# A change to a kernel

A Trainium2 kernel in raw Bass. Each change is traced through the code before it is run; then its result is given, and at the end why.

## The inputs

From the reference program:

~~~python
kernel_name = 'mk_adj_seq_d4_adj_r2_72b908'
~~~

The reference program's inputs, by name, type and shape:

~~~text
x: float32 [32, 256, 256]
adj: int32 [32, 256, 256]
L0_gnn_ln1_g: float32 [256]
L0_gnn_ln1_b: float32 [256]
L0_gnn_ln2_g: float32 [256]
L0_gnn_ln2_b: float32 [256]
L0_gnn_wq: float32 [256, 256]
L0_gnn_bq: float32 [256]
L0_gnn_wk: float32 [256, 256]
L0_gnn_bk: float32 [256]
L0_gnn_wv: float32 [256, 256]
L0_gnn_bv: float32 [256]
L0_gnn_wo: float32 [256, 256]
L0_gnn_bo: float32 [256]
L0_gnn_w1: float32 [256, 1024]
L0_gnn_b1: float32 [1024]
L0_gnn_w2: float32 [1024, 256]
L0_gnn_b2: float32 [256]
L1_gnn_Wq: float32 [256, 256]
L1_gnn_bq: float32 [256]
L1_gnn_Wk: float32 [256, 256]
L1_gnn_bk: float32 [256]
L1_gnn_Wv: float32 [256, 256]
L1_gnn_bv: float32 [256]
L1_gnn_Wo: float32 [256, 256]
L1_gnn_bo: float32 [256]
L1_gnn_gamma: float32 [256]
L1_gnn_beta: float32 [256]
L2_gnn_Wq: float32 [256, 256]
L2_gnn_Wk: float32 [256, 256]
L2_gnn_Wv: float32 [256, 256]
L2_gnn_Wo: float32 [256, 256]
L2_gnn_bo: float32 [256]
L2_gnn_gamma: float32 [256]
L2_gnn_beta: float32 [256]
L3_gnn_Wd: float32 [256, 1024]
L3_gnn_bd: float32 [256]
L3_gnn_Wri: float32 [256, 256]
L3_gnn_bri: float32 [256]
L3_gnn_Wrh: float32 [256, 256]
L3_gnn_brh: float32 [256]
L3_gnn_Wzi: float32 [256, 256]
L3_gnn_bzi: float32 [256]
L3_gnn_Wzh: float32 [256, 256]
L3_gnn_bzh: float32 [256]
L3_gnn_Wni: float32 [256, 256]
L3_gnn_bni: float32 [256]
L3_gnn_Wnh: float32 [256, 256]
L3_gnn_bnh: float32 [256]
L3_gnn_gamma: float32 [256]
L3_gnn_beta: float32 [256]
~~~

## The kernel

This version passes the check below. Parts that the changes do not touch are left out, as marked.

~~~python
from contextlib import ExitStack
import numpy as np
import concourse.bass as bass
from concourse import mybir
F32 = mybir.dt.float32
F32R = mybir.dt.float32r
I32 = mybir.dt.int32
ALU = mybir.AluOpType
ACT = mybir.ActivationFunctionType
P = 128
D = 256
DC = D // P
RT = D // P
W = RT * D
H = 8
HD = D // H
HPC = P // HD
FF = 4 * D
UPS = FF // P // 2
LABELS = 4
SLOTS = 3
CW = 2
BIG = 1e38
QSCALE = float(1.0 / np.sqrt(HD))
LN_EPS = 1e-5
AGG_EPS = 1e-8
GROUPS = [["q0", "k0", "v0", "o0"], ["w1"], ["w2"], ["q1", "k1", "v1", "o1"],
          ["wd"], ["ri", "rh", "zi", "zh"], ["ni", "nh"], ["q2T", "k2T", "v2T", "o2"]]
WIDE = {"w1": 8, "w2": 8, "wd": 8}
NBLOCK = 0
WAT = {}
# ... lines 32 to 37 left out
SCALED = [0, 1, 3, 6, 7]
COLS = ["ln1_g", "ln1_b", "ln2_g", "ln2_b", "bq0", "bk0", "bv0", "bq1", "bk1", "bv1",
        "bd", "bri", "brh", "bzi", "bzh", "bni", "bnh", "b1"]
CAT = {n: DC * j for j, n in enumerate(COLS)}
NCOL = DC * (len(COLS) - 1) + FF // P
ROWV = ["bo0", "b2", "bo1", "bo2", "g1", "be1", "g2", "be2", "g3", "be3"]
RAT = {n: j for j, n in enumerate(ROWV)}
BAT = {"q0": 0, "k0": 2, "v0": 4, "q1": 6, "r": 8, "z": 10, "nh": 12, "b1": 14}
def attention(s, a):
    steps = []
    for t in range(H + 3):
        if t < H:
            steps.append(("score", s, a, t))
        if 2 <= t <= H + 1:
            steps.append(("turn_p", s, a, t - 2))
        if t >= 3:
            steps.append(("pv", s, a, t - 3))
    return steps + [("heads", s, a)]
def before(s):
    return [("stats", s, "in"), "*", "*", ("norm", s, "in"), ("prep", s), ("residual", s, "in"), "*",
            ("turn", s, "in"), "*", "*", ("qk", s, 0), ("v", s, 0)]
def middle(s):
    out = [("turn", s, "heads"), "*", "back", "*", ("proj", s, "o0"), "stats", "*", ("residual", s, "mid"),
           ("stats", s, "mid")]
    out += ["*"] * 3 + [("norm", s, "mid")] + ["*"] * 4 + [("turn", s, "norm"), "rest"] + ["*"] * 7
    for j in range(UPS + 2):
        if j < UPS:
            out.append(("up", s, j))
        if j >= 2:
            out.append(("down", s, j - 2))
    return out + [("mlp_sum", s), ("keeps", s)] + ["*"] * 2 + [("turn", s, "sum"), ("residual", s, "x2")] + ["*"] * 6 + [
        ("qk", s, 1), ("v", s, 1)]
def late(s, nxt):
    out = [("turn", s, "heads"), "*", ("turn_adj", s), "back", "*", ("proj", s, "o1"), "stats", "*",
           ("stats", s, "l1"), ("centre", s, "l1")]
    out += ["*"] * 3 + [("norm", s, "l1"), ("residual", s, "l1"), "*"]
    out += [("turn", s, "norm"), "rest"] + ["*"] * 2 + [("a2", s), ("masks", s)] + ["*"] * 2 + [("score2", s)]
    if nxt:
        out += [("load_adj", s, 1), ("prep", s)]
    out += [("count", s)] + ["*"] * 3 + [("turn_p2", s)] + ["*"] + [("z2", s), "*", ("turn", s, "z2"), "*", "*"]
    out += [("proj", s, "vo2"), ("spread", s, 0), ("spread", s, 1)]
    if nxt:
        out += [("load_x", s, 1)]
    out += [("stats", s, "l2"), ("centre", s, "l2")] + ["*"] * 3
    out += [("norm", s, "l2"), ("hidden", s), "*", ("turn", s, "norm"), "*"]
    out += [("agg", s, 0), ("agg", s, 1), ("agg_low", s, 0), ("agg_low", s, 1)]
    out += [("gates_hid", s, "r"), ("wd", s, 0), ("agg", s, 2)]
    if nxt:
        out += [("stats", s, "in")]
    out += [("wd", s, 1), ("agg", s, 3), ("agg_low", s, 2), ("wd", s, 2), ("agg_low", s, 3)]
    if nxt:
        out += [("norm", s, "in")]
    out += [("wd", s, 3), ("relu", s), ("gates_hid", s, "zn")]
    if nxt:
        out += [("turn", s, "in"), "*", "*"]
    out += [("gates_out", s), ("gates", s)]
    if nxt:
        out += [("qk", s, 0), ("v", s, 0), ("residual", s, "in")]
    return out
def after(s, lin):
    last = {"back": [("turn_back", s)], "stats": [("stats", s, "fin")],
            "rest": [("centre", s, "fin"), ("norm", s, "fin"), ("store", s)]}
    return [step for one in lin for step in (last[one] if one in last else [one])]
def first(lin):
    return [step for step in lin if step not in ("back", "stats", "rest")]
def slot(att, lin):
    att, out = list(att), []
    for step in lin:
        if step != "*":
            out.append(step)
        elif att:
            out.append(att.pop(0))
    return out + att
PROLOGUE = ([("load_adj", 0, 0), ("load_x", 0, 0), ("load_adj", 1, 0), ("load_x", 1, 0)] + slot([], before(0))
            + slot(attention(0, 0), before(1)) + slot(attention(1, 0), first(middle(0)))
            + slot(attention(0, 1), first(middle(1))))
BODY = (slot(attention(1, 1), first(late(0, True))) + slot(attention(0, 0), after(0, late(1, True)))
        + slot(attention(1, 0), after(1, middle(0))) + slot(attention(0, 1), first(middle(1))))
EPILOGUE = (slot(attention(1, 1), first(late(0, False))) + slot([], after(0, late(1, False)))
            + after(1, ["back", "stats", "rest"]))
class Tally:
    def __init__(self, loops):
        self.loops, self.i, self.base, self.rate, self.here = loops, None, {}, {}, {}
        for step in BODY:
            self.rate[step[0]] = self.rate.get(step[0], 0) + 1
            self.rate[step[:2]] = self.rate.get(step[:2], 0) + 1
    def enter(self, step):
        for key in (step[0], step[:2]):
            self.here[key] = self.here.get(key, 0) + 1
    def loop_begins(self, i):
        self.base, self.here, self.i = self.here, {}, i
    def loop_ends(self):
        self.i = None
        keys = set(self.rate) | set(self.base)
        self.here = {k: self.base.get(k, 0) + self.loops * self.rate.get(k, 0) for k in keys}
        self.base = {}
    def recent(self, key):
        return bool(self.here.get(key))
    def value(self, key, per, less):
        n = per * (self.base.get(key, 0) + self.here.get(key, 0)) - less
        if self.i is None or not self.rate.get(key):
            return n
        return self.i * (per * self.rate[key]) + n
def build(nc, x, adj, weights, cols, rows, out):
# ... lines 142 to 145 left out
    with ExitStack() as ctx:
        def sb(name, shape, dt=F32):
            return ctx.enter_context(nc.sbuf_tensor(name, shape, dt))
        def sem(name):
            return ctx.enter_context(nc.semaphore(name))
        WH = sb("WH", [P, NBLOCK, D], F32R)
        WL = sb("WL", [P, NBLOCK, D], F32R)
# ... lines 153 to 160 left out
        ones_r = sb("ones_r", [P, CW], F32R)
# ... lines 162 to 164 left out
        res = sb("res", [P, 2, RT, D])
# ... lines 166 to 171 left out
        V = sb("V", [P, 2, RT, D])
        keep = sb("keep", [P, 2, RT])
        tTh = sb("tTh", [P, 2, DC, D], F32R)
        tTl = sb("tTl", [P, 2, DC, D], F32R)
        hf = sb("hf", [P, 2, W])
# ... lines 177 to 179 left out
        rcnt = sb("rcnt", [P, LABELS * RT])
# ... lines 181 to 186 left out
        S = sb("S", [P, SLOTS, RT, D])
        PT = sb("PT", [P, 2, DC, D])
# ... lines 189 to 191 left out
        bank = ctx.enter_context(nc.psum_tensor("bank", [P, 8, W], F32))
        def halved(b):
            return bank[:, b, :].rearrange("p (c n) -> p c n", c=2)
        def flat(ap):
            return ap.rearrange("p a b -> p (a b)")
        def f32(ap):
            return ap.bitcast(F32)
# ... lines 199 to 202 left out
        mask = [[qh[:, s, :, :], ql[:, s, :, :], tTh[:, 1, :, :], tTl[:, 1, :, :]] for s in range(2)]
# ... lines 204 to 207 left out
        def wt(half, name, c, lo, hi):
            n = FF // D if name == "w1" else 1
            a = WAT[name] + c * n
            return half[:, a:a + n, :].rearrange("p b d -> p (b d)")[:, lo:hi]
        def col(name, c=0):
            return colv[:, CAT[name] + c:CAT[name] + c + 1]
        def bcol(name, c=0):
            return bias[:, BAT[name] + c:BAT[name] + c + 1]
        def row(name):
            return rowv[:, RAT[name], :]
# ... lines 218 to 232 left out
        cent_ok = sem("cent_ok")
        norm_ok = sem("norm_ok")
        res_ok = sem("res_ok")
        turn_mm = sem("turn_mm")
        turn_hi, turn_lo = sem("turn_hi"), sem("turn_lo")
# ... lines 238 to 260 left out
        cnt_mm, cnt_eps, rc_ok, rcol_ok = sem("cnt_mm"), sem("cnt_eps"), sem("rc_ok"), sem("rcol_ok")
        spread_mm, spread_ok = sem("spread_mm"), sem("spread_ok")
        agg_mm, agg_ok, agg_hi, agg_lo = sem("agg_mm"), sem("agg_ok"), sem("agg_hi"), sem("agg_lo")
# ... lines 264 to 267 left out
        gate_act = sem("gate_act")
        pre_ok = sem("pre_ok")
        cand_ok = sem("cand_ok")
        mix_ok = sem("mix_ok")
        back_mm = sem("back_mm")
        block = ctx.enter_context(nc.Block())
        def walk(e, tally, ops):
            def run(steps):
                for step in steps:
                    tally.enter(step)
                    if step[0] in ops:
                        ops[step[0]](*step[1:])
            run(PROLOGUE)
            with e.Fori(0, loops) as i:
                tally.loop_begins(i)
                run(BODY)
            tally.loop_ends()
            run(EPILOGUE)
        def waiter(e, tally):
            def wait(s, key, per=1, less=0, alone=False):
                ins = e.wait_ge(s, tally.value(key, per, less))
                if alone:
                    ins.then_inc(waited, 1)
            return wait
        def group_span(j):
            return WAT[GROUPS[j][0]], sum(WIDE.get(n, DC) for n in GROUPS[j])
        @block.sync
        def _(e):
            t = Tally(loops)
            wait = waiter(e, t)
            e.dma_start(colv[:, :], cols).then_inc(s_vecs, 16)
            e.dma_start(rowv[:, :, :], rows).then_inc(s_vecs, 16)
            at = 0
            for j, names in enumerate(GROUPS):
                n = sum(WIDE.get(m, DC) for m in names) * D
                if j >= 1:
                    e.wait_ge(s_wlo, j)
                e.dma_start(stage[:, 0:n], weights[:, at:at + n]).then_inc(s_staged, 16)
                at += n
            def load_adj(s, ahead):
                g = s if t.i is None else t.i * 2 + (2 * ahead + s)
                if ahead:
                    wait(adjT_mm, "turn_adj", alone=True)
                e.dma_start(adjb[:, s, :, :], adj_v[bass.ds(g, 1), :, :, :].rearrange("a p r d -> (a p) r d")).then_inc(adj_in[s], 16)
            def load_x(s, ahead):
                g = s if t.i is None else t.i * 2 + (2 * ahead + s)
                if ahead:
                    wait(turn_hi, "turn", alone=True)
                    wait(res_ok, "residual", alone=True)
                    wait(spread_mm, "spread", alone=True)
                e.dma_start(xin[:, s, :, :], x_v[bass.ds(g, 1), :, :, :].rearrange("a p r d -> (a p) r d")).then_inc(x_in[s], 16)
            def store(s):
                g = 2 * loops + s if t.i is None else t.i * 2 + s
                wait(norm_ok, "norm", 2, alone=True)
                e.dma_start(out_v[bass.ds(g, 1), :, :, :].rearrange("a p r d -> (a p) r d"), y[:, s, :, :]).then_inc(stored[s], 16)
            walk(e, t, {"load_adj": load_adj, "load_x": load_x, "store": store})
            for s in range(2):
                wait(stored[s], ("store", s), 16)
        @block.gpsimd
        def _(e):
# ... lines 328 to 336 left out
            e.wait_ge(s_rowfix, 2)
            def stats(s, which):
                wait(var_ok, "stats")
                e.tensor_tensor(rstd[:, s, :], rstd[:, s, :], power[:, :], ALU.pow).then_inc(rstd_ok, 1)
            def prep(s):
                f, n0, n1 = flat(adjf[s]), nb[:, s, 0, :], nb[:, s, 1, :]
                if t.i is not None:
                    wait(mask_ok, "masks", LABELS)
                    wait(score2_max, "score2", 2)
                wait(adj_in[s], ("load_adj", s), 16, alone=True)
                e.tensor_copy(f, flat(adjb[:, s, :, :])).then_inc(mask_bias, 1)
                wait(mask_bias, "prep", 4, 3, alone=True)
                e.tensor_scalar(n0, f, -0.1, 1.0, ALU.mult, ALU.mult).then_inc(prep_step, 1)
                e.tensor_scalar(n1, f, 0.0, BIG, ALU.is_le, ALU.mult).then_inc(prep_step, 1)
                wait(prep_step, "prep", 3, 1)
                e.tensor_tensor(n0, n0, f, ALU.mult).then_inc(prep_step, 1)
                wait(prep_step, "prep", 3)
                e.tensor_tensor(n0, n0, n1, ALU.add).then_inc(mask_bias, 1)
                wait(mask_bias, "prep", 4, 2, alone=True)
                e.tensor_scalar(n1, f, 0.0, BIG, ALU.is_equal, ALU.mult).then_inc(mask_bias, 2)
            def residual(s, which):
                src, name = {"in": (xin, "bo0"), "mid": (y, "b2"), "x2": (y, "bo1"), "l1": (nx, "bo2")}[which]
                if which == "in":
                    wait(x_in[s], ("load_x", s), 16)
                    if t.i is not None:
                        wait(mix_ok, "gates", 4)
                elif which == "mid":
                    wait(proj_ok, "proj")
                elif which == "x2":
                    wait(sum_ok, "mlp_sum")
                else:
                    wait(norm_ok, "norm", 2)
                for r in range(RT):
                    op = e.tensor_tensor(res[:, s, r, :], src[:, s, r, :], row(name), ALU.add)
                op.then_inc(res_ok, 1)
            def high(slot, done):
                e.tensor_scalar(hh[:, slot, :], hf[:, slot, :], 1.0, 0.0, ALU.mult, ALU.add).then_inc(done, 1)
            def up(s, j):
                if j >= 2:
                    wait(down_mm, "down", 1, -1)
                wait(up_act, "up", 2, alone=True)
                high(j % 2, up_hi)
            def hidden(s):
                wait(norm_ok, "norm", 2, alone=True)
                e.tensor_scalar(flat(hidh[s]), flat(nx[:, s, :, :]), 1.0, 0.0, ALU.mult, ALU.add).then_inc(hid_hi, 1)
            def agg(s, d):
                if d >= 2:
                    wait(wd_mm, "wd")
                wait(agg_ok, "agg", alone=True)
                high(d % 2, agg_hi)
            def relu(s):
                wait(relu_ok, "relu", 2, alone=True)
                high(0, relu_hi)
            walk(e, t, {"prep": prep, "stats": stats, "residual": residual, "up": up, "hidden": hidden, "agg": agg,
                        "relu": relu})
        @block.scalar
        def _(e):
            t = Tally(loops)
            wait = waiter(e, t)
            for j in range(len(GROUPS) - 1):
                a, n = group_span(j)
                e.wait_ge(s_staged, 16 * (j + 1))
                if j in SCALED:
                    e.wait_ge(s_scaled, SCALED.index(j) + 1)
                e.activation(flat(WH[:, a:a + n, :]), stage[:, 0:n * D], ACT.Copy).then_inc(s_whi, 1)
            for j, name in enumerate(("qk2", "vo2")):
                e.wait_ge(s_prod, j + 1)
                e.activation(flat(WH[:, WAT[name]:WAT[name] + DC, :]), bank[:, 4 + j, :], ACT.Copy).then_inc(s_whi, 1)
            def copy(dst, src, done):
                e.activation(dst, src, ACT.Copy).then_inc(done, 1)
            def turn(s, src):
                wait(turn_mm, "turn")
                copy(flat(tTh[:, int(src == "in"), :, :]), bank[:, 4, :], turn_hi)
            def qk(s, a):
                for n, (dst, b) in enumerate(((qh, 5), (kh, 6))):
                    wait(qk_mm, "qk", 2, 1 - n)
                    for m in range(DC):
                        bc = bcol("q%d" % a, m) if n == 0 else (bcol("k0", m) if a == 0 else col("bk1", m))
                        e.activation(dst[:, s, m, :], halved(b)[:, m, :], ACT.Identity, bias=bc).then_inc(qk_hi, 1)
            def v(s, a):
                wait(v_mm, "v")
                copy(flat(V[:, s, :, :]), bank[:, 7, :], v_ok)
            def score(s, a, h):
                for r in range(RT):
                    wait(score_max, "score", 2, 1 - r)
                    e.activation(S[:, h % SLOTS, r, :], S[:, h % SLOTS, r, :], ACT.Exp, bias=nmax[:, h % SLOTS, r:r + 1],
                                 scale=-1.0, accum_out=rsum[:, r, h:h + 1]).then_inc(prob_ok, 1)
            def turn_p(s, a, h):
                wait(turn_p_mm, "turn_p")
                if h >= 2:
                    wait(pv_mm, "pv")
                copy(flat(PT[:, h % 2, :, :]), bank[:, 2, :], turn_p_ok)
            def up(s, j):
                wait(up_mm, "up")
                if j >= 2:
                    wait(up_lo, "up", 1, 2)
                for f in range(2):
                    e.activation(hf[:, j % 2, f * D:f * D + D], halved(6 + j % 2)[:, f, :], ACT.Gelu,
                                 bias=bcol("b1", 2 * j + f)).then_inc(up_act, 1)
            def mlp_sum(s):
                e.activation(spare[:, :], power[:, 0:1], ACT.Exp).then_inc(table_in, 1)
            def a2(s):
                wait(a2_mm, "a2")
                copy(flat(kh[:, s, :, :]), bank[:, 5, :], a2_hi)
            def score2(s):
                for r in range(RT):
                    wait(score2_max, "score2", 2, 1 - r)
                    e.activation(hf[:, 0, r * D:r * D + D], hf[:, 0, r * D:r * D + D], ACT.Exp, bias=nmax2[:, r:r + 1],
                                 scale=-1.0, accum_out=rsum2[:, r:r + 1]).then_inc(prob2_ok, 1)
            def turn_p2(s):
                wait(turn_p2_mm, "turn_p2")
                copy(hf[:, 1, :], bank[:, 7, :], turn_p2_ok)
            def turn_adj(s):
                wait(adjT_mm, "turn_adj")
                copy(flat(adjT[s]), bank[:, 7, :], adjT_ok)
            def spread(s, p):
                wait(spread_mm, "spread")
                copy(flat(rc[:, 2 * p:2 * p + 2, :]), bank[:, 6 + p, :], spread_ok)
            def relu(s):
                wait(wd_mm, "wd")
                for m in range(DC):
                    e.activation(hf[:, 0, m * D:m * D + D], halved(4)[:, m, :], ACT.Relu, bias=col("bd", m)).then_inc(relu_ok, 1)
            def gates(s):
                wait(hid_mm, "gates_out")
                for m in range(DC):
                    e.activation(res[:, s, m, :], halved(7)[:, m, :], ACT.Identity, bias=bcol("nh", m)).then_inc(gate_act, 1)
                for less, b, name, dst in ((2, 5, "r", hf[:, 1, :]), (1, 6, "z", hf[:, 0, :])):
                    wait(out_mm, "gates_out", 3, less)
                    for m in range(DC):
                        e.activation(dst[:, m * D:m * D + D], halved(b)[:, m, :], ACT.Tanh, bias=bcol(name, m),
                                     scale=0.5).then_inc(gate_act, 1)
                wait(pre_ok, "gates", 2)
                for m in range(DC):
                    e.activation(res[:, s, m, :], hf[:, 1, m * D:m * D + D], ACT.Tanh, bias=col("bni", m)).then_inc(cand_ok, 1)
            walk(e, t, {"turn": turn, "qk": qk, "v": v, "score": score, "turn_p": turn_p, "up": up, "mlp_sum": mlp_sum, "a2": a2,
                        "score2": score2, "turn_p2": turn_p2, "turn_adj": turn_adj, "spread": spread, "relu": relu,
                        "gates": gates})
        @block.vector
        def _(e):
# ... lines 476 to 487 left out
            def spread(src, n):
                for c in range(DC):
                    tsc(vb[:, c, :], ones[:, :], src(c), None, ALU.mult).then_inc(s_vb, 1)
            def scale(lo, n, by, const):
                part = stage[:, lo:lo + n]
                if by is None:
                    return tsc(part, part, const, None, ALU.mult)
                return tsc(part, part, by, const, ALU.mult, ALU.mult)
            def split_low(j, a, n, src):
                e.wait_ge(s_whi, j + 1)
                tt(flat(WL[:, a:a + n, :]), src, f32(flat(WH[:, a:a + n, :])), ALU.subtract).then_inc(s_wlo, 1)
            for j in range(len(GROUPS)):
# ... lines 500 to 526 left out
                elif j == 6:
                    scale(DC * D, DC * D, None, 0.5).then_inc(s_scaled, 1)
                elif j == 7:
                    scale(0, DC * D, None, -1.0 / float(np.sqrt(D))).then_inc(s_scaled, 1)
                if j < len(GROUPS) - 1:
                    a, n = group_span(j)
# ... lines 533 to 535 left out
            def source(s, which):
                return halved(6) if which == "fin" else (xin if which == "in" else y)[:, s, :, :]
            def keeps(s):
                wait(mask_bias, "prep", 4)
                e.tensor_reduce(keep[:, s, :], nbias[s][1], mybir.AxisListType.X, ALU.min).then_inc(keep_ok, 1)
                wait(keep_ok, "keeps", 2, 1)
                tsc(keep[:, s, :], keep[:, s, :], 1.0, None, ALU.is_lt).then_inc(keep_ok, 1)
            def stats(s, which):
                src = source(s, which)
                if which == "in":
                    wait(x_in[s], ("load_x", s), 16)
                elif which == "fin":
                    wait(back_mm, "turn_back")
                else:
                    wait(proj_ok, "proj")
                for r in range(RT):
                    e.bn_stats(st[:, r, :], src[:, r, :]).then_inc(stat_ok, 1)
                for r in range(RT):
                    wait(stat_ok, "stats", 2, 1 - r, alone=True)
                    e.bn_aggr(mv[:, s, r, :], st[:, r, :]).then_inc(mean_ok, 1)
                wait(mean_ok, "stats", 2)
                tsc(rstd[:, s, :], mv[:, s, :, 1], LN_EPS, None, ALU.add).then_inc(var_ok, 1)
            def gains(which):
                n = {"l1": "1", "l2": "2", "fin": "3"}[which]
                return row("g" + n), row("be" + n)
            def centre(s, which):
                src, dst = source(s, which), (y if which == "fin" else nx)
                for r in range(RT):
                    wait(mean_ok, "stats", 2, 1 - r)
                    stt(dst[:, s, r, :], src[:, r, :], mv[:, s, r, 0:1], gains(which)[0], ALU.subtract, ALU.mult).then_inc(cent_ok, 1)
            def norm(s, which):
                wait(rstd_ok, "stats")
                for r in range(RT):
                    if which in ("in", "mid"):
                        tsc(nx[:, s, r, :], source(s, which)[:, r, :], mv[:, s, r, 0:1], rstd[:, s, r:r + 1],
                            ALU.subtract, ALU.mult).then_inc(norm_ok, 1)
                    else:
                        dst = (y if which == "fin" else nx)[:, s, r, :]
                        wait(cent_ok, "centre", 2, 1 - r)
                        stt(dst, dst, rstd[:, s, r:r + 1], gains(which)[1], ALU.mult, ALU.add).then_inc(norm_ok, 1)
            def turn(s, src):
                wait(turn_hi, "turn")
                w = int(src == "in")
                tt(flat(tTl[:, w, :, :]), bank[:, 4, :], f32(flat(tTh[:, w, :, :])), ALU.subtract).then_inc(turn_lo, 1)
            def qk(s, a):
                for n, (hi, lo, b) in enumerate(((qh, ql, 5), (kh, kl, 6))):
                    wait(qk_hi, "qk", 4, 2 - 2 * n)
                    for m in range(DC):
                        bc = bcol("q%d" % a, m) if n == 0 else (bcol("k0", m) if a == 0 else col("bk1", m))
                        stt(lo[:, s, m, :], halved(b)[:, m, :], bc, f32(hi[:, s, m, :]), ALU.add, ALU.subtract).then_inc(qk_lo, 1)
            def score(s, a, h):
                if h >= SLOTS:
                    wait(turn_p_mm, "turn_p")
                if h == 0:
                    wait(mask_bias, "prep", 4)
                wait(score_mm, "score", alone=True)
                for r in range(RT):
                    e.tensor_tensor_reduce(S[:, h % SLOTS, r, :], halved(h % 2)[:, r, :], nbias[s][a][:, r, :], 1.0, 3.3e38,
                                           ALU.add, ALU.min, nmax[:, h % SLOTS, r:r + 1]).then_inc(score_max, 1)
            def heads(s, a):
                wait(pv_mm, "pv")
                e.reciprocal(flat(rec[:, :, :]), flat(rsum[:, :, :])).then_inc(rec_ok, 1)
                wait(rec_ok, "heads")
                tt(flat(nx[:, s, :, :]).rearrange("p (n e) -> p n e", e=HD),
                   bank[:, 3, :].rearrange("p (n e) -> p n e", e=HD),
                   flat(rec[:, :, :]).unsqueeze(2).to_broadcast([P, RT * H, HD]), ALU.mult).then_inc(heads_ok, 1)
            def proj(s, name):
                if name == "o0" and t.i is not None:
                    wait(stored[s], ("store", s), 16)
                wait(proj_mm, "proj")
                wait(res_ok, "residual")
                tt(flat(y[:, s, :, :]), bank[:, 5, :], flat(res[:, s, :, :]), ALU.add).then_inc(proj_ok, 1)
            def low(slot, done):
                tt(hl[:, slot, :], hf[:, slot, :], f32(hh[:, slot, :]), ALU.subtract).then_inc(done, 1)
            def up(s, j):
                wait(up_hi, "up")
                low(j % 2, up_lo)
            def agg_low(s, d):
                wait(agg_hi, "agg", 1, 1 - d % 2)
                low(d % 2, agg_lo)
            def mlp_sum(s):
                wait(down_mm, "down")
                wait(res_ok, "residual")
                tt(flat(y[:, s, :, :]), bank[:, 5, :], flat(res[:, s, :, :]), ALU.add).then_inc(sum_ok, 1)
            def a2(s):
                wait(a2_hi, "a2")
                tt(flat(kl[:, s, :, :]), bank[:, 5, :], f32(flat(kh[:, s, :, :])), ALU.subtract).then_inc(a2_lo, 1)
            def score2(s):
                wait(score2_mm, "score2", alone=True)
                for r in range(RT):
                    e.tensor_tensor_reduce(hf[:, 0, r * D:r * D + D], halved(6)[:, r, :], nbias[s][1][:, r, :],
                                           keep[:, s, r:r + 1], 3.3e38, ALU.add, ALU.min, nmax2[:, r:r + 1]).then_inc(score2_max, 1)
            def z2(s):
                wait(z2_mm, "z2")
                e.reciprocal(rec2[:, :], rsum2[:, :]).then_inc(rec2_ok, 1)
                wait(rec2_ok, "z2")
                for r in range(RT):
                    tsc(y[:, s, r, :], halved(5)[:, r, :], rec2[:, r:r + 1], None, ALU.mult).then_inc(z2_ok, 1)
            def hidden(s):
                wait(hid_hi, "hidden")
                tt(flat(hidl[s]), flat(nx[:, s, :, :]), f32(flat(hidh[s])), ALU.subtract).then_inc(hid_lo, 1)
            def masks(s):
                wait(adjT_ok, "turn_adj")
                for l in range(LABELS):
                    tsc(flat(mask[s][l]), flat(adjT[s]), float(l + 1), None, ALU.is_equal).then_inc(mask_ok, 1)
            def count(s):
                wait(cnt_mm, "count")
                tsc(rcnt[:, :], bank[:, 4, 0:LABELS * RT * CW:CW], AGG_EPS, None, ALU.add).then_inc(cnt_eps, 1)
                wait(cnt_eps, "count")
                e.reciprocal(rcnt[:, :], rcnt[:, :]).then_inc(rc_ok, 1)
                wait(rc_ok, "count")
                for n in range(LABELS * RT):
                    ins = tsc(rspread[s][n // 4][:, n % 4, :], ones[:, :], rcnt[:, n:n + 1], None, ALU.mult)
                ins.then_inc(rcol_ok, 1)
            def agg(s, d):
                wait(agg_mm, "agg")
                wait(spread_ok, "spread")
                if d >= 2:
                    wait(agg_lo, "agg_low", 1, 1 - d % 2)
                tt(hf[:, d % 2, :].rearrange("p (c m) -> p c m", c=DC), halved(6 + d % 2),
                   rc[:, d, :].unsqueeze(1).to_broadcast([P, DC, D]), ALU.mult).then_inc(agg_ok, 1)
            def relu(s):
                wait(relu_hi, "relu")
                low(0, relu_lo)
            def gates(s):
                r, z, n = hf[:, 1, :], hf[:, 0, :], flat(res[:, s, :, :])
                wait(gate_act, "gates", 6, 2)
                stt(r, r, 1.0, n, ALU.add, ALU.mult).then_inc(pre_ok, 1)
                wait(pre_ok, "gates", 2, 1)
                wait(out_mm, "gates_out", 3)
                tt(r, bank[:, 4, :], r, ALU.add).then_inc(pre_ok, 1)
                wait(cand_ok, "gates", 2)
                tt(r, f32(flat(tTh[:, 0, :, :])), n, ALU.subtract).then_inc(mix_ok, 1)
                wait(mix_ok, "gates", 4, 3)
                tt(r, r, f32(flat(tTl[:, 0, :, :])), ALU.add).then_inc(mix_ok, 1)
                wait(mix_ok, "gates", 4, 2)
                stt(r, z, 1.0, r, ALU.add, ALU.mult).then_inc(mix_ok, 1)
                wait(mix_ok, "gates", 4, 1)
                stt(flat(y[:, s, :, :]), r, 0.5, n, ALU.mult, ALU.add).then_inc(mix_ok, 1)
            walk(e, t, {"keeps": keeps, "stats": stats, "centre": centre, "norm": norm, "turn": turn, "qk": qk,
                        "score": score, "heads": heads, "proj": proj, "mlp_sum": mlp_sum, "a2": a2, "score2": score2,
                        "z2": z2, "hidden": hidden, "masks": masks, "count": count, "agg": agg, "relu": relu,
                        "up": up, "agg_low": agg_low, "gates": gates})
        @block.tensor
        def _(e):
            t = Tally(loops)
            wait = waiter(e, t)
            def mm3(dst, left, right, first=True, last=True, shared=False):
                (lh, ll), (rh, rl) = left, right
                e.matmul(dst, lh, rh, start=first, stop=False, skip_group_check=shared)
                e.matmul(dst, lh, rl, start=False, stop=False, skip_group_check=shared)
                return e.matmul(dst, ll, rh, start=False, stop=last, skip_group_check=shared)
            def w2(name, c, lo, n):
                return wt(WH, name, c, lo, lo + n), wt(WL, name, c, lo, lo + n)
            def tT(c, lo=0, n=D, new=0):
                return tTh[:, new, c, lo:lo + n], tTl[:, new, c, lo:lo + n]
            def by_feature(b, name, m, first=True, last=True, shared=False, new=0):
                for c in range(DC):
                    ins = mm3(halved(b)[:, m, :], w2(name, c, m * P, P), tT(c, new=new), first and c == 0,
                              last and c == DC - 1, shared)
                return ins
            def by_row(b, name, new=0):
                for r in range(RT):
                    for c in range(DC):
                        ins = mm3(halved(b)[:, r, :], tT(c, r * P, P, new), w2(name, c, 0, D), c == 0, c == DC - 1)
                return ins
            def staged(block, c, lo, n, width=D):
                a = block * D + c * width + lo
                return stage[:, a:a + n]
# ... lines 705 to 730 left out
                for m in range(DC):
                    for c in range(DC):
                        ins = e.matmul(halved(4 + n)[:, m, :], staged(2 * DC * n, c, m * P, P), staged(2 * DC * n + DC, c, 0, D),
                                       start=c == 0, stop=c == DC - 1)
                ins.then_inc(s_prod, 1)
            e.wait_ge(s_wlo, len(GROUPS) + 1)
            e.wait_ge(s_ident, 1)
            def turn(s, src):
                rows = y if src in ("sum", "z2") else nx
                if src == "heads":
                    wait(heads_ok, "heads")
                    if t.recent("gates"):
                        wait(mix_ok, "gates", 4, 2)
                elif src in ("norm", "in"):
                    wait(norm_ok, "norm", 2)
                elif src == "sum":
                    wait(sum_ok, "mlp_sum")
                else:
                    wait(z2_ok, "z2", 2)
                if src == "in" and t.i is not None:
                    wait(relu_ok, "relu", 2)
                for c in range(DC):
                    for r in range(RT):
                        ins = e.transpose(halved(4)[:, c, r * P:r * P + P], rows[:, s, r, c * P:c * P + P], ident[:, :])
                ins.then_inc(turn_mm, 1)
            def qk(s, a):
                wait(turn_lo, "turn")
                if a == 0 and t.i is not None:
                    wait(gate_act, "gates", 6)
                for b, name in ((5, "q%d" % a), (6, "k%d" % a)):
                    for m in range(DC):
                        ins = by_feature(b, name, m, new=int(a == 0))
                    ins.then_inc(qk_mm, 1)
            def v(s, a):
                by_row(7, "v%d" % a, int(a == 0)).then_inc(v_mm, 1)
            def score(s, a, h):
                c, p = h // HPC, h % HPC * HD
                if h == 0:
                    wait(qk_lo, "qk", 4)
                if h >= 2:
                    wait(score_max, "score", 2, 4)
                for r in range(RT):
                    ins = mm3(halved(h % 2)[:, r, :],
                              (qh[p:p + HD, s, c, r * P:r * P + P], ql[p:p + HD, s, c, r * P:r * P + P]),
                              (kh[p:p + HD, s, c, :], kl[p:p + HD, s, c, :]))
                ins.then_inc(score_mm, 1)
            def turn_p(s, a, h):
                wait(prob_ok, "score", 2, 2 * (min(h + 2, H - 1) - h))
                if h >= 1:
                    wait(turn_p_ok, "turn_p", 1, 1)
                for k in range(DC):
                    for r in range(RT):
                        ins = e.transpose(halved(2)[:, k, r * P:r * P + P], S[:, h % SLOTS, r, k * P:k * P + P], ident[:, :])
                ins.then_inc(turn_p_mm, 1)
            def pv(s, a, h):
                if h == 0:
                    wait(v_ok, "v")
                wait(turn_p_ok, "turn_p", 1, 1 if h + 1 < H else 0)
                for r in range(RT):
                    for k in range(DC):
                        ins = e.matmul(halved(3)[:, r, h * HD:h * HD + HD], PT[:, h % 2, k, r * P:r * P + P],
                                       V[:, s, k, h * HD:h * HD + HD], start=k == 0, stop=k == DC - 1)
                ins.then_inc(pv_mm, 1)
            def proj(s, name):
                wait(turn_lo, "turn")
                by_row(5, name).then_inc(proj_mm, 1)
            def up(s, j):
                wait(turn_lo, "turn")
                if j >= 2:
                    wait(up_act, "up", 2, 4)
                for f in range(2):
                    for c in range(DC):
                        ins = mm3(halved(6 + j % 2)[:, f, :], w2("w1", c, (2 * j + f) * P, P), tT(c), c == 0, c == DC - 1)
                ins.then_inc(up_mm, 1)
            def down(s, j):
                wait(up_lo, "up", 1, min(j + 2, UPS - 1) - j)
                for f in range(2):
                    for r in range(RT):
                        at = f * D + r * P
                        ins = mm3(halved(5)[:, r, :], (hh[:, j % 2, at:at + P], hl[:, j % 2, at:at + P]),
                                  w2("w2", 2 * j + f, 0, D), (j, f, r) == (0, 0, 0), (j, f) == (UPS - 1, 1), True)
                ins.then_inc(down_mm, 1)
            def a2(s):
                wait(turn_lo, "turn")
                for m in range(DC):
                    ins = by_feature(5, "qk2", m)
                ins.then_inc(a2_mm, 1)
            def score2(s):
                wait(a2_lo, "a2")
                for r in range(RT):
                    for c in range(DC):
                        ins = mm3(halved(6)[:, r, :], (kh[:, s, c, r * P:r * P + P], kl[:, s, c, r * P:r * P + P]), tT(c),
                                  c == 0, c == DC - 1)
                ins.then_inc(score2_mm, 1)
            def turn_p2(s):
                wait(prob2_ok, "score2", 2)
                for k in range(DC):
                    for r in range(RT):
                        ins = e.transpose(halved(7)[:, k, r * P:r * P + P], hf[:, 0, r * D + k * P:r * D + k * P + P], ident[:, :])
                ins.then_inc(turn_p2_mm, 1)
            def z2(s):
                wait(turn_p2_ok, "turn_p2")
                for r in range(RT):
                    for k in range(DC):
                        ins = e.matmul(halved(5)[:, r, :], hf[:, 1, k * D + r * P:k * D + r * P + P], nx[:, s, k, :],
                                       start=k == 0, stop=k == DC - 1)
                ins.then_inc(z2_mm, 1)
            def turn_adj(s):
                wait(v_ok, "v")
                if t.recent("gates"):
                    wait(gate_act, "gates", 6)
                for k in range(DC):
                    for r in range(RT):
                        ins = e.transpose(halved(7)[:, k, r * P:r * P + P], adjf[s][:, r, k * P:k * P + P], ident[:, :])
                ins.then_inc(adjT_mm, 1)
            def count(s):
                wait(mask_ok, "masks", LABELS)
                for l in range(LABELS):
                    for r in range(RT):
                        at = (l * RT + r) * CW
                        for k in range(DC):
                            ins = e.matmul(bank[:, 4, at:at + CW], mask[s][l][:, k, r * P:r * P + P], ones_r[:, :],
                                           start=k == 0, stop=k == DC - 1)
                ins.then_inc(cnt_mm, 1)
            def spread(s, p):
                wait(rcol_ok, "count")
                for n in range(2 * RT):
                    ins = e.transpose(bank[:, 6 + p, n * P:n * P + P], rspread[s][p][:, n, :], ident[:, :])
                ins.then_inc(spread_mm, 1)
            def agg(s, d):
                if d == 0:
                    wait(spread_ok, "spread")
                wait(hid_lo, "hidden")
                if d >= 2:
                    wait(agg_ok, "agg", 1, 2)
                for c in range(DC):
                    for k in range(DC):
                        for n, half in enumerate((hidh[s], hidl[s])):
                            ins = e.matmul(halved(6 + d % 2)[:, c, :], half[:, k, c * P:c * P + P], mask[s][d][:, k, :],
                                           start=(k, n) == (0, 0), stop=(k, n) == (DC - 1, 1))
                ins.then_inc(agg_mm, 1)
            def wd(s, d):
                wait(agg_lo, "agg_low", 1, 1 if d == 0 else 0)
                for c in range(DC):
                    for m in range(DC):
                        ins = mm3(halved(4)[:, m, :], w2("wd", DC * d + c, m * P, P),
                                  (hh[:, d % 2, c * D:c * D + D], hl[:, d % 2, c * D:c * D + D]),
                                  (d, c, m) == (0, 0, 0), (d, c) == (LABELS - 1, DC - 1), True)
                ins.then_inc(wd_mm, 1)
            def gates_hid(s, which):
                if which == "r":
                    wait(turn_lo, "turn")
                    for m in range(DC):
                        by_feature(5, "rh", m, first=m == 0, last=False, shared=True)
                else:
                    for m in range(DC):
                        by_feature(6, "zh", m, first=m == 0, last=False, shared=True)
                    for m in range(DC):
                        ins = by_feature(7, "nh", m)
                    ins.then_inc(hid_mm, 1)
            def gates_out(s):
                wait(relu_lo, "relu")
                for b, name, fresh in ((5, "ri", False), (6, "zi", False), (4, "ni", True)):
                    if fresh and t.i is not None:
                        wait(turn_lo, "turn")
                    for m in range(DC):
                        for c in range(DC):
                            ins = mm3(halved(b)[:, m, :], w2(name, c, m * P, P),
                                      (hh[:, 0, c * D:c * D + D], hl[:, 0, c * D:c * D + D]),
                                      fresh and c == 0, c == DC - 1, not fresh)
                    ins.then_inc(out_mm, 1)
            def turn_back(s):
                wait(mix_ok, "gates", 4)
                wait(qk_lo, "qk", 4)
                for r in range(RT):
                    for c in range(DC):
                        ins = e.transpose(halved(6)[:, r, c * P:c * P + P], y[:, s, c, r * P:r * P + P], ident[:, :])
                ins.then_inc(back_mm, 1)
            walk(e, t, {"turn": turn, "qk": qk, "v": v, "score": score, "turn_p": turn_p, "pv": pv, "proj": proj,
                        "up": up, "down": down, "a2": a2, "score2": score2, "turn_p2": turn_p2, "z2": z2,
                        "turn_adj": turn_adj, "count": count, "spread": spread, "agg": agg, "wd": wd, "gates_hid": gates_hid,
                        "gates_out": gates_out, "turn_back": turn_back})
def kernel(**inputs):
    import numpy as _np
    import concourse.bacc as _bacc
# ... lines 916 to 918 left out
    def chunks(w):
        return w.reshape(w.shape[0] // P, P, w.shape[1]).transpose(1, 0, 2).reshape(P, -1)
# ... lines 921 to 942 left out
    args = [nc.dram_tensor(n, v.shape, _mybir.dt.from_np(v.dtype), kind="ExternalInput").ap() for n, v in arrays.items()]
    args.append(nc.dram_tensor("out", a["x"].shape, _mybir.dt.float32, kind="ExternalOutput").ap())
# ... lines 945 to 948 left out
~~~

## The check

Each version is built for the chip and then run in the instruction-level simulator with its race detector on. The run must end, and the outputs must be finite and agree with the reference within bounds. A version can fail by a data race, a semaphore race, a deadlock, NaN or inf, wrong values, a read of memory that it has not written, or a refusal by the build. The simulator fills memory that was never written with NaN and refuses most reads of bytes that still belong to an earlier tile.

## Change 1, to the kernel above

~~~diff
--- before.py
+++ after.py
@@ -57,9 +57,8 @@
     return [("stats", s, "in"), "*", "*", ("norm", s, "in"), ("prep", s), ("residual", s, "in"), "*",
             ("turn", s, "in"), "*", "*", ("qk", s, 0), ("v", s, 0)]
 def middle(s):
-    out = [("turn", s, "heads"), "*", "back", "*", ("proj", s, "o0"), "stats", "*", ("residual", s, "mid"),
-           ("stats", s, "mid")]
-    out += ["*"] * 3 + [("norm", s, "mid")] + ["*"] * 4 + [("turn", s, "norm"), "rest"] + ["*"] * 7
+    out = [("turn", s, "heads"), "*", "*", ("proj", s, "o0"), "*", ("residual", s, "mid"), ("stats", s, "mid")]
+    out += ["*"] * 3 + [("norm", s, "mid"), "back"] + ["*"] * 4 + [("turn", s, "norm"), "stats", "centre", "norm"] + ["*"] * 7
     for j in range(UPS + 2):
         if j < UPS:
             out.append(("up", s, j))
@@ -68,26 +67,26 @@
     return out + [("mlp_sum", s), ("keeps", s)] + ["*"] * 2 + [("turn", s, "sum"), ("residual", s, "x2")] + ["*"] * 6 + [
         ("qk", s, 1), ("v", s, 1)]
 def late(s, nxt):
-    out = [("turn", s, "heads"), "*", ("turn_adj", s), "back", "*", ("proj", s, "o1"), "stats", "*",
-           ("stats", s, "l1"), ("centre", s, "l1")]
-    out += ["*"] * 3 + [("norm", s, "l1"), ("residual", s, "l1"), "*"]
-    out += [("turn", s, "norm"), "rest"] + ["*"] * 2 + [("a2", s), ("masks", s)] + ["*"] * 2 + [("score2", s)]
+    out = [("turn", s, "heads"), "*", ("turn_adj", s), "*", ("proj", s, "o1"), "*", ("stats", s, "l1"), ("centre", s, "l1"),
+           "*", "back", "*", "*", ("norm", s, "l1"), ("residual", s, "l1"), "*", ("turn", s, "norm"), "stats", "*",
+           "centre", "*", ("a2", s), "norm", "*", "*", ("score2", s), ("masks", s)]
     if nxt:
         out += [("load_adj", s, 1), ("prep", s)]
-    out += [("count", s)] + ["*"] * 3 + [("turn_p2", s)] + ["*"] + [("z2", s), "*", ("turn", s, "z2"), "*", "*"]
+    out += ["*"] * 2 + [("turn_p2", s), "*", ("count", s), "*", "*", ("z2", s), "*", ("turn", s, "z2"), "*", "*"]
     out += [("proj", s, "vo2"), ("spread", s, 0), ("spread", s, 1)]
     if nxt:
         out += [("load_x", s, 1)]
     out += [("stats", s, "l2"), ("centre", s, "l2")] + ["*"] * 3
-    out += [("norm", s, "l2"), ("hidden", s), "*", ("turn", s, "norm"), "*"]
+    out += [("norm", s, "l2"), ("hidden", s), "*", ("turn", s, "norm")]
     out += [("agg", s, 0), ("agg", s, 1), ("agg_low", s, 0), ("agg_low", s, 1)]
-    out += [("gates_hid", s, "r"), ("wd", s, 0), ("agg", s, 2)]
+    out += [("gates_hid", s, "r"), ("wd", s, 0), ("agg", s, 2), ("wd", s, 1), ("agg_low", s, 2), ("agg", s, 3),
+            ("wd", s, 2), ("agg_low", s, 3)]
     if nxt:
         out += [("stats", s, "in")]
-    out += [("wd", s, 1), ("agg", s, 3), ("agg_low", s, 2), ("wd", s, 2), ("agg_low", s, 3)]
+    out += [("wd", s, 3)]
     if nxt:
         out += [("norm", s, "in")]
-    out += [("wd", s, 3), ("relu", s), ("gates_hid", s, "zn")]
+    out += [("relu", s), ("gates_hid", s, "zn")]
     if nxt:
         out += [("turn", s, "in"), "*", "*"]
     out += [("gates_out", s), ("gates", s)]
@@ -95,11 +94,11 @@
         out += [("qk", s, 0), ("v", s, 0), ("residual", s, "in")]
     return out
 def after(s, lin):
-    last = {"back": [("turn_back", s)], "stats": [("stats", s, "fin")],
-            "rest": [("centre", s, "fin"), ("norm", s, "fin"), ("store", s)]}
+    last = {"back": [("turn_back", s)], "stats": [("stats", s, "fin")], "centre": [("centre", s, "fin")],
+            "norm": [("norm", s, "fin"), ("store", s)]}
     return [step for one in lin for step in (last[one] if one in last else [one])]
 def first(lin):
-    return [step for step in lin if step not in ("back", "stats", "rest")]
+    return [step for step in lin if step not in ("back", "stats", "centre", "norm")]
 def slot(att, lin):
     att, out = list(att), []
     for step in lin:
@@ -114,7 +113,7 @@
 BODY = (slot(attention(1, 1), first(late(0, True))) + slot(attention(0, 0), after(0, late(1, True)))
         + slot(attention(1, 0), after(1, middle(0))) + slot(attention(0, 1), first(middle(1))))
 EPILOGUE = (slot(attention(1, 1), first(late(0, False))) + slot([], after(0, late(1, False)))
-            + after(1, ["back", "stats", "rest"]))
+            + after(1, ["back", "stats", "centre", "norm"]))
 class Tally:
     def __init__(self, loops):
         self.loops, self.i, self.base, self.rate, self.here = loops, None, {}, {}, {}
@@ -359,7 +358,7 @@
                 if which == "in":
                     wait(x_in[s], ("load_x", s), 16)
                     if t.i is not None:
-                        wait(mix_ok, "gates", 4)
+                        wait(mix_ok, "gates", 5)
                 elif which == "mid":
                     wait(proj_ok, "proj")
                 elif which == "x2":
@@ -387,8 +386,20 @@
             def relu(s):
                 wait(relu_ok, "relu", 2, alone=True)
                 high(0, relu_hi)
+            def gates(s):
+                mix, z, n = flat(y[:, s, :, :]), hf[:, 0, :], flat(res[:, s, :, :])
+                e.tensor_tensor(mix, f32(flat(tTh[:, 0, :, :])), f32(flat(tTl[:, 0, :, :])), ALU.add).then_inc(mix_ok, 1)
+                wait(gate_act, "gates", 6, alone=True)
+                e.tensor_scalar(z, z, 0.5, 0.5, ALU.mult, ALU.add).then_inc(mix_ok, 1)
+                wait(cand_ok, "gates", 2)
+                wait(mix_ok, "gates", 5, 3)
+                e.tensor_tensor(mix, mix, n, ALU.subtract).then_inc(mix_ok, 1)
+                wait(mix_ok, "gates", 5, 2)
+                e.tensor_tensor(mix, mix, z, ALU.mult).then_inc(mix_ok, 1)
+                wait(mix_ok, "gates", 5, 1)
+                e.tensor_tensor(mix, mix, n, ALU.add).then_inc(mix_ok, 1)
             walk(e, t, {"prep": prep, "stats": stats, "residual": residual, "up": up, "hidden": hidden, "agg": agg,
-                        "relu": relu})
+                        "relu": relu, "gates": gates})
         @block.scalar
         def _(e):
             t = Tally(loops)
@@ -611,7 +622,7 @@
                 wait(up_hi, "up")
                 low(j % 2, up_lo)
             def agg_low(s, d):
-                wait(agg_hi, "agg", 1, 1 - d % 2)
+                wait(agg_hi, "agg", 1, 1 if d == 0 else 0)
                 low(d % 2, agg_lo)
             def mlp_sum(s):
                 wait(down_mm, "down")
@@ -640,7 +651,7 @@
                     tsc(flat(mask[s][l]), flat(adjT[s]), float(l + 1), None, ALU.is_equal).then_inc(mask_ok, 1)
             def count(s):
                 wait(cnt_mm, "count")
-                tsc(rcnt[:, :], bank[:, 4, 0:LABELS * RT * CW:CW], AGG_EPS, None, ALU.add).then_inc(cnt_eps, 1)
+                tsc(rcnt[:, :], bank[:, 6, 0:LABELS * RT * CW:CW], AGG_EPS, None, ALU.add).then_inc(cnt_eps, 1)
                 wait(cnt_eps, "count")
                 e.reciprocal(rcnt[:, :], rcnt[:, :]).then_inc(rc_ok, 1)
                 wait(rc_ok, "count")
@@ -651,27 +662,19 @@
                 wait(agg_mm, "agg")
                 wait(spread_ok, "spread")
                 if d >= 2:
-                    wait(agg_lo, "agg_low", 1, 1 - d % 2)
+                    wait(agg_lo, "agg_low", 1, 1)
                 tt(hf[:, d % 2, :].rearrange("p (c m) -> p c m", c=DC), halved(6 + d % 2),
                    rc[:, d, :].unsqueeze(1).to_broadcast([P, DC, D]), ALU.mult).then_inc(agg_ok, 1)
             def relu(s):
                 wait(relu_hi, "relu")
                 low(0, relu_lo)
             def gates(s):
-                r, z, n = hf[:, 1, :], hf[:, 0, :], flat(res[:, s, :, :])
+                r, n = hf[:, 1, :], flat(res[:, s, :, :])
                 wait(gate_act, "gates", 6, 2)
                 stt(r, r, 1.0, n, ALU.add, ALU.mult).then_inc(pre_ok, 1)
                 wait(pre_ok, "gates", 2, 1)
                 wait(out_mm, "gates_out", 3)
                 tt(r, bank[:, 4, :], r, ALU.add).then_inc(pre_ok, 1)
-                wait(cand_ok, "gates", 2)
-                tt(r, f32(flat(tTh[:, 0, :, :])), n, ALU.subtract).then_inc(mix_ok, 1)
-                wait(mix_ok, "gates", 4, 3)
-                tt(r, r, f32(flat(tTl[:, 0, :, :])), ALU.add).then_inc(mix_ok, 1)
-                wait(mix_ok, "gates", 4, 2)
-                stt(r, z, 1.0, r, ALU.add, ALU.mult).then_inc(mix_ok, 1)
-                wait(mix_ok, "gates", 4, 1)
-                stt(flat(y[:, s, :, :]), r, 0.5, n, ALU.mult, ALU.add).then_inc(mix_ok, 1)
             walk(e, t, {"keeps": keeps, "stats": stats, "centre": centre, "norm": norm, "turn": turn, "qk": qk,
                         "score": score, "heads": heads, "proj": proj, "mlp_sum": mlp_sum, "a2": a2, "score2": score2,
                         "z2": z2, "hidden": hidden, "masks": masks, "count": count, "agg": agg, "relu": relu,
@@ -740,7 +743,7 @@
                 if src == "heads":
                     wait(heads_ok, "heads")
                     if t.recent("gates"):
-                        wait(mix_ok, "gates", 4, 2)
+                        wait(pre_ok, "gates", 2)
                 elif src in ("norm", "in"):
                     wait(norm_ok, "norm", 2)
                 elif src == "sum":
@@ -796,6 +799,8 @@
                 by_row(5, name).then_inc(proj_mm, 1)
             def up(s, j):
                 wait(turn_lo, "turn")
+                if j == 0 and t.recent("gates"):
+                    wait(cent_ok, "centre", 2)
                 if j >= 2:
                     wait(up_act, "up", 2, 4)
                 for f in range(2):
@@ -849,7 +854,7 @@
                     for r in range(RT):
                         at = (l * RT + r) * CW
                         for k in range(DC):
-                            ins = e.matmul(bank[:, 4, at:at + CW], mask[s][l][:, k, r * P:r * P + P], ones_r[:, :],
+                            ins = e.matmul(bank[:, 6, at:at + CW], mask[s][l][:, k, r * P:r * P + P], ones_r[:, :],
                                            start=k == 0, stop=k == DC - 1)
                 ins.then_inc(cnt_mm, 1)
             def spread(s, p):
@@ -900,7 +905,7 @@
                                       fresh and c == 0, c == DC - 1, not fresh)
                     ins.then_inc(out_mm, 1)
             def turn_back(s):
-                wait(mix_ok, "gates", 4)
+                wait(mix_ok, "gates", 5)
                 wait(qk_lo, "qk", 4)
                 for r in range(RT):
                     for c in range(DC):
~~~

### Trace

1. Hunks in order.
- `middle`: `back` moves behind `norm mid`, and fin `stats` moves behind `turn norm` (bank 6, y, mv, rstd).
- `late`: the fin steps spread out, `masks` goes behind `score2`, `count` behind `turn_p2`, and wd/agg/agg_low are reordered.
- `after`, `first`, EPILOGUE: "rest" splits into "centre" and "norm".
- `residual` "in": mix_ok per step goes from 4 to 5.
- GpSimd gains `gates`: five ops over y, hf slot 0, res, tTh/tTl slot 0.
- Vector: `agg_low` and `agg` offsets change, `count` reads bank 6, and `gates` loses four ops.
- PE: `turn` "heads" waits pre_ok instead of mix_ok; `up` gains a cent_ok wait; `count` writes bank 6; `turn_back` waits mix_ok 5 per gates.

2. Stars in the new `late`: 7 after `residual l1`, 9 around fin stats and centre, 11 before `score2`, 13 before `turn_p2`, 16 before `z2`, 19 after `turn z2`, 22 before `norm l2`, 23 after `hidden`, 25 after `turn in`. `attention` has 8+8+8+1 = 25 steps, so heads still falls before `gates_out`. No attention step is left over.

3. agg/wd counts for one late step, base zero. `agg_low 0` waits agg_hi 2-1 = 1 and `agg_low 1` waits 2. Vector `agg 2` waits agg_lo 2-1 = 1, which covers the read of hf slot 0. GpSimd `agg 2` waits wd_mm 1, so hh slot 0 is free. PE `wd 1` waits agg_lo 2. `agg_low 2` now waits agg_hi 3, right for slot 0; hl slot 0 was read by wd 0, covered through agg_hi. Vector `agg 3` waits agg_lo 3-1 = 2. GpSimd `agg 3` waits wd_mm 2, so hh slot 1 is free after wd 1. PE `agg 3` waits agg_ok 4-2 = 2 for bank 7. `wd 2` waits agg_lo 3 and `wd 3` waits 4. No cycle appears: each wait names an earlier item.

4. Does `count` in bank 6 collide? PE `turn_p2` waits `prob2_ok`, which follows score2_max, so Vector has left bank 6. `count` comes after it on PE. `spread 0` writes bank 6 behind `wait(rcol_ok, "count")`, after Vector's read. Masks are awaited through `mask_ok`; they write qh, ql and slot 1 of tTh/tTl, while score2 reads kh/kl and slot 0. Closed.

5. Does fin data in bank 6 survive? In `late`, `turn_back` is followed by fin stats and centre, then Vector `a2`; PE `score2` waits `a2_lo`, and Vector is a FIFO queue whose next op starts after the former drains by the Trainium skill's VectorE page. In `middle`, `up 0` waits `cent_ok` for all centres listed so far, fin included. `centre l1` and `norm l1` have no fin centre between them, so `wait(cent_ok, "centre", 2, 1 - r)` keeps its meaning. The y slot stored by `store` is next rewritten at `proj o0`, behind `stored[s]`. Closed.

6. GpSimd `gates`, operands: y, hf, res, tTh and tTl are all SBUF, so no PSUM operand is used. Formula: old y = 0.5(z+1)(h-n)+n; new z' = 0.5z+0.5 and (h-n)z'+n, the same value. Increments total five. Op 3 waits 5k-3, both earlier ops; op 4 waits 5k-2; op 5 waits 5k-1. `wait(gate_act, "gates", 6)` covers z, and `cand_ok` 2 covers n.

7. Are the inputs of op 1 ready? It has no wait of its own. GpSimd `relu` before it waited relu_ok, which follows wd_mm; PE had waited `turn_lo` in `gates_hid r` for slot 0. The old readers of y, `turn z2`, `stats l2` and `centre l2`, lie behind norm_ok awaited in `hidden`. Closed for RAW and for y.

8. Who may overwrite slot 0 of tTh/tTl after op 1? In BODY, `late(0, True)` ends with gates(0), qk(0,0), v(0,0), residual; next comes `turn(1, "heads")`. ScalarE then runs `copy(flat(tTh[:, int(src == "in"), :, :]), bank[:, 4, :], turn_hi)` with slot 0, behind `turn_mm` only. Vector then writes slot 0 of tTl behind `turn_hi`.

9. The old PE line `wait(mix_ok, "gates", 4, 2)` waited for two mixes, exactly the two that read tTh and tTl. The new line is `wait(pre_ok, "gates", 2)`. pre_ok is raised by Vector after `stt(r, r, 1.0, n...)` and the bank 4 add. These wait gate_act and out_mm, neither raised by GpSimd op 1.

10. Could another path carry op 1 to that copy? PE: gates_out waits relu_lo, which goes back to `relu_hi`, raised on GpSimd before op 1, and in the loop turn_lo; qk(0,0) waits turn_lo and gate_act; v waits nothing; turn waits heads_ok (already raised before gates_out by step 2) and pre_ok. ScalarE: gates waits hid_mm, out_mm, pre_ok; qk waits qk_mm; v waits v_mm; turn waits turn_mm. Vector: gates, then qk on qk_hi, then turn on turn_hi. The next GpSimd increments that any engine awaits are mix_ok and residual's res_ok. res_ok is awaited first in Vector `proj`, after the slot 0 writes. mix_ok is awaited in `turn_back`, later still, and in GpSimd's own gates and residual. Sync waits do not feed this chain. No path exists.

11. Is the same true at the next pair? After gates(1) the first listed step is `turn(0, "heads")` of middle(0), with the same waits: same gap. In the epilogue, gates(0) to turn(1, heads) too. In time op 1 would normally finish well before, since the tanh chain and qk come between; but engines are independent per the Trainium skill's overview, and a delayed GpSimd would read the heads transpose instead of the hidden state.

12. hf slot 0 and res: later writers of hf slot 0 (`score2`, `up`) follow Vector `proj`, whose res_ok wait sits behind residual "in", which waited mix_ok 5 and is itself the next writer of res. Within the loop this closes.

13. Forecast: counts, banks and arithmetic hold, so values would probably be right in the simulated timing. The removed mix_ok wait leaves GpSimd's read of tTh/tTl slot 0 unordered against ScalarE's and Vector's next write, in every loop trip. A race detector based on ordering should report it; a pass would need the detector to accept mere timing. The allocation and preamble lines are left out, but none of them sits in this chain.

Verdict before the run: it fails with a data race (chance of passing: 11 in 100).

### Result

The version failed with a data race.

~~~text
RaceCondition: Single-core race (core 0)
WRITE(tTh) without proper synchronization with prior op READ(tTh) which is Pool instruction #63, but this WRITE is only synchronized with Pool instructions through #62.
Prior Instruction I-312 :  PL TensorTensor out=[dt.float32@y_set:[[1024, 128], [1, 512]]] in=[dt.float32@tTh_set:[[1024, 128], [1, 512]], dt.float32@tTl_set:[[1024, 128], [1, 512]]] op=AluOpType.add  update:S[mix_ok]++1
Current Instruction I-1017 : ACT Activation wait:S[turn_mm]>=R[Activation_tmp_1014] out=[dt.float32r@tTh_set:[[1024, 128], [1, 512]]] in=[dt.float32@bank_set+2048:[[4096, 128], [1, 512]], 0, 1, 0] func=ActivationFunctionType.Copy  update:S[turn_hi]++1
~~~

## Trying a fix

Steps 8 to 10 found this fault: I-312, Pool #63, is the first add of the new `gates`; I-1017 is ScalarE's slot 0 copy behind `turn_mm`, ordered only through #62. `turn` "heads" needs that add's `mix_ok` as well as `pre_ok`, which guards bank 4.

~~~diff
--- before.py
+++ after.py
@@ -745,4 +745,5 @@
                     if t.recent("gates"):
                         wait(pre_ok, "gates", 2)
+                        wait(mix_ok, "gates", 5, 3)
                 elif src in ("norm", "in"):
                     wait(norm_ok, "norm", 2)
~~~

The new wait counts the first two of five increments, so the add is done before `turn_mm` releases the writes to `tTh` and `tTl`. The third increment follows a wait for both, so the count is no semaphore race. The second needs `gate_act`, whose PE inputs precede this turn, so no cycle arises. The risk is a second race hidden by the first, likeliest in the reordered steps or the aliases that are left out. Chance of passing: 80 in 100.

The patched version passed the check.

The run confirms that the added wait orders the slot 0 reads before the next writes and that no second fault was hidden; the patched version was not run on a chip. The patch cures the race but orders more than the copy needs: the count of two also takes in the scaling of `z`, so the heads transpose can no longer overtake that operation. No other place needs mending. The whole change otherwise stays.

## Why change 1 failed

The deciding rule is the check's own: two conflicting accesses on different engines need a semaphore path between them. The Trainium skill's overview likewise says that engines run in parallel and synchronize only through semaphores.

Before the change Vector read both halves of slot 0, and `wait(mix_ok, "gates", 4, 2)` on PE covered those two reads before a heads transpose could release the copy. A chip is exposed too: a late GpSimd would mix in the heads transpose. No run here shows that such a delay occurs.

The trace in hindsight. Steps 8, 9 and 10 found the fault. Step 2 is false for the epilogue: its claims that heads falls before `gates_out` and that no attention step is left over fail for `late(0, False)`, which has 23 stars for 25 attention steps, so `pv` of head 7 and `heads` land after `gates`. Step 10's "already raised before gates_out by step 2" therefore fails in the epilogue, though Vector's `heads` waits only `pv_mm` and `rec_ok`, so the gap of step 11 stands. Step 11 misstates the order after `gates(1)`: `qk(1, 0)`, `v(1, 0)` and `residual(1, "in")` are listed before `turn(0, "heads")`, which is only the first listed step of the next part; none of them waits for op 1 on the way to `turn_mm`, so its conclusion holds. Step 5 leans too hard on the drain, since the page it names also says that a next operation that is not held starts earlier; its conclusion about bank 6 needs only the order of Vector's queue, and the patched run reported no race there. The failing run settles the doubt in step 13: the detector does not accept mere timing. The patched version's pass bears out that the counts, banks and arithmetic hold. The missing order was found from printed lines alone.

To carry over. When a read moves to another engine, find the wait that protected the buffer's next write and check that its replacement semaphore is raised by, or after, the moved read. A semaphore from the read's old engine no longer covers it, unless that engine waits for the moved read before the increment.
